# A change to a kernel

A Trainium2 kernel in raw Bass. Each change is traced through the code before it is run; then its result is given, and at the end why.

## The inputs

The reference program's inputs, by name, type and shape:

~~~text
x: float32 [2, 2048, 512]
cond_1024: float32 [2, 512]
L0_cond_Wx: float32 [512, 512]
L0_cond_Wh: float32 [512, 512]
L0_cond_b: float32 [512]
L0_ffn_w1: float32 [2048, 512]
L0_ffn_b1: float32 [2048]
L0_ffn_w2: float32 [512, 2048]
L0_ffn_b2: float32 [512]
~~~

## The kernel

This version passes the check below. Parts that the changes do not touch are left out, as marked.

~~~python
from contextlib import ExitStack
import concourse.bass as bass
from concourse import mybir
ALU = mybir.AluOpType
ACT = mybir.ActivationFunctionType
F32 = mybir.dt.float32
BF16 = mybir.dt.bfloat16
F16 = mybir.dt.float16
U16 = mybir.dt.uint16
I16 = mybir.dt.int16
I32 = mybir.dt.int32
AX_X = mybir.AxisListType.X
# ... lines 13 to 16 left out
KT = D // P
# ... lines 18 to 32 left out
GTOK = 512
NTOK = BATCH * T
GROUPS = NTOK // GTOK
# ... lines 36 to 48 left out
LAST = 4
# ... lines 50 to 54 left out
def tokens(g):
    return TOKENS[g]
# ... lines 57 to 64 left out
ORDER = (LAST, 3, 0, 1, 2, 5, 6, 7)
BY_QUARTERS = (1, 2, 3, 4, 5, 6, 7)
PLAIN = (0,)
HALF_F = FT // 2
FIRST_OWN = 5
# ... lines 70 to 81 left out
    before = [e for e in range(i) if FIRST_BANK[e] == FIRST_BANK[i]]
# ... lines 83 to 98 left out
HQ_RING = 8
# ... lines 100 to 107 left out
def rnn_ffn_program(nc, xT, h0T, wx, wh, bT, w1, b1T, w2, b2T, ident, yT):
    with ExitStack() as ctx:
# ... lines 110 to 170 left out
        def xb(n):
            return part(xb_at[n], KT * GTOK).rearrange("p (k t) -> p k t", k=KT)
# ... lines 173 to 178 left out
        def fetched_pair(g, f):
            at = places[SPILLED.index(g) * QUARTERS + f // QUARTERS] + f % QUARTERS * GTOK
            return part(at, 2 * GTOK).rearrange("p (e t) -> p e t", e=2)
        def kept_at(g, f):
            if g in SPILLED:
                return places[SPILLED.index(g) * QUARTERS + f // QUARTERS] + f % QUARTERS * GTOK
# ... lines 185 to 271 left out
        ones_set = sem("ones_set")
        wh_link = sem("wh_link")
        wh_split = sem("wh_split")
        w_link = sem("w_link")
        w1_turned = sem("w1_turned")
        w2_turned = sem("w2_turned")
        xw_acc = sem("xw_acc")
        xw_kept = sem("xw_kept")
        x_sums_ready = sem("x_sums_ready")
        wx_sums_ready = sem("wx_sums_ready")
        product = {n: sem(f"product{n}") for n in range(1, 8)}
        kept_p1 = sem("kept_p1")
        kept_p16 = sem("kept_p16")
        kept_p167 = sem("kept_p167")
        kept_10 = sem("kept_10")
        added_00 = sem("added_00")
        added_01 = sem("added_01")
        added_11 = sem("added_11")
        bits_set = sem("bits_set")
        guess_laid = sem("guess_laid")
        guess_z = sem("guess_z")
        guess_ready = sem("guess_ready")
        z_ready = sem("z_ready")
        sum_ready = sem("sum_ready")
        state_ready = sem("state_ready")
        fix_bits_set = sem("fix_bits_set")
        fixed_laid = sem("fixed_laid")
        fixed_z = sem("fixed_z")
        fixed_ready = sem("fixed_ready")
        error_ready = sem("error_ready")
        error_link = sem("error_link")
        fixed_copied = sem("fixed_copied")
        seams_moved = sem("seams_moved")
        stat_link = sem("stat_link")
        stat_ready = sem("stat_ready")
        stat_turned = sem("stat_turned")
        row_ready = sem("row_ready")
        stat_spread = sem("stat_spread")
        seams_judged = sem("seams_judged")
        seams_counted = sem("seams_counted")
        row_known = sem("row_known")
        row_spread = sem("row_spread")
        again_link = sem("again_link")
        q_again = sem("q_again")
        second_again = sem("second_again")
        scales_again = sem("scales_again")
        made_again = sem("made_again")
        kept_again = sem("kept_again")
        flag_ready = sem("flag_ready")
        flag_seen = sem("flag_seen")
        repair_begun = sem("repair_begun")
        sc_link = sem("sc_link")
        first_kept = sem("first_kept")
        q_ready = sem("q_ready")
        acc_ready = sem("acc_ready")
        first_acc = sem("first_acc")
        vector_kept = sem("vector_kept")
        half_ready = sem("half_ready")
        acc_seen = sem("acc_seen")
        acc_kept = sem("acc_kept")
        spare_kept = sem("spare_kept")
        kept_seen = sem("kept_seen")
        spilled = [sem(f"spilled{n}") for n in range(QUARTERS)]
        fetched = [sem(f"fetched{n}") for n in range(QUARTERS)]
        hid_ready = sem("hid_ready")
        hid_spread = sem("hid_spread")
        sums_scale_ready = sem("sums_scale_ready")
        scales1_ready = sem("scales1_ready")
        scales2_ready = sem("scales2_ready")
        relu_ready = sem("relu_ready")
        own_rounded = sem("own_rounded")
        own_ready = sem("own_ready")
        whole_made = sem("whole_made")
        whole_sums = sem("whole_sums")
        w2_sums = sem("w2_sums")
        quarter_made = sem("quarter_made")
        quarter_taken = sem("quarter_taken")
        last_tile_made = sem("last_tile_made")
        hq_used = sem("hq_used")
        y_acc = sem("y_acc")
# ... lines 352 to 358 stand in the diff
        xT_v = xT.rearrange("(k p) (g t) -> g p k t", p=P, t=GTOK)
        yT_v = yT.rearrange("(k p) (g t) -> g k p t", p=P, t=GTOK)
        xTk_v = xT.rearrange("(k p) (g t) -> g k p t", p=P, t=GTOK)
# ... lines 362 to 368 stand in the diff
            with engine.If(flag != 0):
                with engine.Fori(1, CHUNKS) as r:
                    again = load_flag(engine)
                    with engine.If(again != 0):
                        repair(r)
                then()
        def wx_part(c, r):
            return wx_sb[:, 2 * c:2 * c + 2, r * HALF:(r + 1) * HALF]
        def x_part(i, c, t):
            return x_in[:, X_ORDER[i], 2 * c:2 * c + 2, t * HALF:(t + 1) * HALF]
        def x_sum(i, n):
            if n == 3:
                return x_part(i, 0, 1)
            if i < GROUPS - 2:
                free = xw_area[:, X_ORDER[GROUPS - 2 + i % 2] * KT * GTOK:][:, 0:KT * GTOK]
            else:
                free = x_in[:, X_ORDER[i - (GROUPS - 2)]].rearrange("p k t -> p (k t)")
            at = (1, 2, 4).index(n) * 2 * HALF
            return free[:, at:at + 2 * HALF].rearrange("p (k t) -> p k t", k=2)
        def xw_part(i, r, t):
            first = X_ORDER[i] * SLOTS_PER_GROUP + t * (SLOTS_PER_GROUP // 2)
            return xw[:, first:first + SLOTS_PER_GROUP // 2, 2 * r:2 * r + 2, :]
        block = ctx.enter_context(nc.Block())
        @block.sync
        def _(sp):
            wx_v = wx.rearrange("(k p) n -> k p n", p=P)
            for k in range(KT):
                nc.sync.dma_start(wx_sb[:, k, :], wx_v[k]).then_inc(wx_in[k], 16)
            nc.sync.dma_start(b_sb[:, :], bT).then_inc(small_in, 16)
            nc.sync.dma_start(id32[:, :], ident).then_inc(small_in, 16)
            def load_x(i, par, first=False):
                if not first:
                    sp.wait_ge(x_landed[par], (i - 2) * 8 if par == 0 else (i - 1) * 8)
                nc.sync.dma_start(x_in[:, X_ORDER[i]], xT_v[X_ORDER[i]]).then_inc(x_landed[par], 16)
            def load_w(g, par, piece):
                sp.wait_ge(w_in_free, g + 1)
                nc.sync.dma_start(*piece).then_inc(w_landed[par], 16)
            def w1_piece(i, par):
                return w_in[:, par, :].rearrange("p (a d) -> p a d", a=4), w1_v[i]
            load_x(1, 1, first=True)
            load_w(0, 0, w1_piece(0, 0))
            load_x(2, 0, first=True)
            nc.sync.dma_start(wh_sb[:, :, :], wh.rearrange("(k p) n -> p k n", p=P)).then_inc(wh_in, 16)
            load_w(1, 1, w1_piece(1, 1))
            load_x(3, 1)
            load_x(4, 0)
            load_w(2, 0, w1_piece(2, 0))
            load_x(5, 1)
            load_w(3, 1, w1_piece(3, 1))
            load_x(6, 0)
            load_w(4, 0, (w_in[:, 0, :], w2_v[0]))
            load_x(7, 1)
            for i in range(5, GROUPS):
                load_w(i, i % 2, (w_in[:, i % 2, :], w2_v[i - 4]))
            sp.wait_ge(product[3], GROUPS - 1)
            sp.wait_ge(w_in_free, 2 + KT)
            for n in range(FT):
                nc.sync.dma_start_transpose(w1t[:, :, n * P:(n + 1) * P],
                                            w1_ints[:, n, :]).then_inc(w1_turned, 16)
            sp.wait_ge(w1_turned, 16 * FT)
            sp.wait_ge(w_in_free, 2 + 2 * KT)
            for i in range(KT):
                nc.sync.dma_start_transpose(w2t[:, :, i * P:(i + 1) * P],
                                            w2_ints[:, i, :]).then_inc(w2_turned, 16)
            piece = keep_words // QUARTERS
            per = PAIRS // QUARTERS
            for s, g in enumerate(SPILLED):
                for n in range(QUARTERS):
                    sp.wait_ge(acc_kept, ACC_RING + TURNS.index(g) * PAIRS + (n + 1) * per)
                    if s > 0:
                        sp.wait_ge(spilled[n], 16 * s)
                    at = STORED_AT[g] * keep_words + n * piece
                    nc.sync.dma_start(spill[s, :, n * piece:(n + 1) * piece],
                                      keep_flat[:, at:at + piece]).then_inc(spilled[n], 16)
            def quarters_to(g):
                return BY_QUARTERS.index(ORDER.index(g)) + 1
            def fetch(k):
                s, n = k // QUARTERS, k % QUARTERS
                if k < 2:
                    sp.wait_ge(relu_ready, PAIRS - len(OWN))
                    sp.wait_ge(own_ready, len(OWN))
                else:
                    held = 3 if k < 2 + QUARTERS else 0 if k < 2 + 2 * QUARTERS else 1
                    sp.wait_ge(quarter_made, 7 * quarters_to(held))
                sp.wait_ge(spilled[n], 16 * SPILL)
                if s > 0:
                    sp.wait_ge(fetched[n], 16 * s)
                nc.sync.dma_start(part(places[k], quarter_words),
                                  spill[s, :, n * piece:(n + 1) * piece]).then_inc(fetched[n], 16)
            def store(n):
                for d in range(KT):
                    sp.wait_ge(y_ready, Y_RING + n * KT + d + 1)
                    nc.sync.dma_start(yT_v[tokens(ORDER[n]), d], xb(n)[:, d]).then_inc(y_stored[d], 16)
            def store_last(n):
                def store_half(d, t):
                    cols = slice(t * HALF, (t + 1) * HALF)
                    nc.sync.dma_start(yT_v[tokens(ORDER[n]), d][:, cols],
                                      xb(n)[:, d, cols]).then_inc(y_stored[d], 16)
                sp.wait_ge(quarter_taken, TAKEN * len(BY_QUARTERS))
                for d in (2, 3):
                    store_half(d, 1)
                for d in range(2):
                    sp.wait_ge(y_ready, Y_RING + n * KT + d + 1)
                    nc.sync.dma_start(yT_v[tokens(ORDER[n]), d], xb(n)[:, d]).then_inc(y_stored[d], 16)
                for d in (2, 3):
# ... lines 474 to 484 stand in the diff
            sp.wait_ge(relu_ready, 1)
            sp.wait_ge(own_ready, 1)
            load_again(1)
# ... lines 488 to 513 stand in the diff
            for d in range(KT):
                sp.wait_ge(y_stored[d], 16 * GROUPS + (16 if d >= 2 else 0))
        @block.gpsimd
        def _(pool):
            nc.gpsimd.dma_start(states[:, 0, :, 0:BATCH], h0T).then_inc(h0_in, 16)
            nc.gpsimd.dma_start(b1_sb[:, :], b1T).then_inc(b12_in, 16)
            nc.gpsimd.dma_start(b2_sb[:, :], b2T).then_inc(b12_in, 16)
            nc.gpsimd.memset(ones[:, :], 1.0).then_inc(ones_set, 1)
            nc.gpsimd.memset(ones_col[:, :], 1.0).then_inc(ones_set, 1)
            def x_sums(i):
                pool.wait_ge(x_landed[i % 2], i * 8 + 8 * (i % 2))
                if i == GROUPS - 2:
                    pool.wait_ge(xw_acc, KT)
                elif i > 2:
                    pool.wait_ge(product[4], i - 2)
                if i == GROUPS - 1:
                    pool.wait_ge(product[3], 1)
                done = 4 * (i - 1)
                nc.gpsimd.tensor_tensor(x_sum(i, 1), x_part(i, 0, 1), x_part(i, 0, 0),
                                        ALU.subtract).then_inc(x_sums_ready, 1)
                pool.wait_ge(x_sums_ready, done + 1)
                nc.gpsimd.tensor_tensor(x_sum(i, 3), x_part(i, 1, 1), x_part(i, 0, 1),
                                        ALU.subtract).then_inc(x_sums_ready, 1)
                nc.gpsimd.tensor_tensor(x_sum(i, 2), x_part(i, 1, 1), x_sum(i, 1),
                                        ALU.subtract).then_inc(x_sums_ready, 1)
                pool.wait_ge(x_sums_ready, done + 3)
                nc.gpsimd.tensor_tensor(x_sum(i, 4), x_part(i, 1, 0), x_sum(i, 2),
# ... lines 541 to 550 stand in the diff
        def _(pe):
            pe.sem_inc(acc_kept, ACC_RING)
            pe.sem_inc(hq_used, HQ_RING)
            pe.sem_inc(y_ready, Y_RING)
            pe.sem_inc(y_half, 1)
            def idle_products(n, at, weights, source):
                for _ in range(n):
                    nc.tensor.matmul(bank[:, at, :], weights, source, start=True, stop=True)
            pe.wait_ge(idle_set, 1)
            idle_products(IDLE_START, 7, idle_in[:, 0:P], idle_in)
            def half_product(n, at, weights, x_half, first=False):
                for k in range(2):
                    for j in range(2):
                        mm = nc.tensor.matmul(bank[:, at, j * HALF:(j + 1) * HALF],
                                              weights[:, k, j * P:(j + 1) * P], x_half[:, k, :],
                                              start=(first and j == 0 and k == 0), stop=(k == 1),
                                              skip_group_check=True)
                    if k == 0 and n == GUESS_FROM:
                        for at_guess in range(4, 8):
                            idle = nc.tensor.matmul(bank[:, at_guess, 0:2 * COLS], idle_in[:, 0:P],
                                                    idle_in[:, 0:2 * COLS], start=True, stop=True)
                        idle.then_inc(bits_set, 1)
                    elif k == 0 and guess_of(n) is not None:
                        if guess_of(n) == STEPS - GUESS + 1:
                            pe.wait_ge(wh_split, 1)
                        guess_step(guess_of(n))
                return mm
            def guess_bank(s, j):
                return bank[:, 4 + 2 * (s % 2) + j // 2, (j % 2) * COLS:(j % 2) * COLS + SEAM]
            def guess_step(s):
                n = s - (STEPS - GUESS)
                pe.wait_ge(guess_laid, n)
                for j in range(KT):
                    for k in range(KT):
                        if j == 0 and k % 2 == 0:
                            pe.wait_ge(guess_ready, 2 * (n - 1) + k // 2 + 1)
                        mm = nc.tensor.matmul(guess_bank(s, j), wh_high[:, k, j * P:(j + 1) * P],
                                              guess[:, (n - 1) % 2, k, 0:SEAM], start=False,
                                              stop=(k == KT - 1), skip_group_check=True)
                    if j % 2 == 1:
                        mm.then_inc(guess_z, 1)
            def products(n, at, state, between=None):
                for j, k in MAIN_ORDER:
                    if j == 0:
                        pe.wait_ge(state_ready, n * KT + k + 1)
                    mm = nc.tensor.matmul(bank[:, at + j, 0:COLS], wh_sb[:, k, j * P:(j + 1) * P],
                                          state(k), start=(k == 0), stop=(k == KT - 1))
                    if k == KT - 1:
                        mm.then_inc(z_ready, 1)
                    if between is not None and (j, k) == (KT - 1, 1):
                        between()
            def main_pass(first, until=STEPS):
                with pe.Fori(0, until // 2) as half:
                    s = half * 2
                    for par in range(2):
                        if par == 1:
                            pe.wait_ge(kept_10, 2 * (GROUPS - 1))
                            pe.wait_ge(added_01, GROUPS - 1)
                        products(first + s + par, 4 - 4 * par, lambda k: states[:, s + par, k, :])
            def fix_step(t):
                def add(j, k):
                    at = 4 + 2 * (t % 2) + j // 2
                    first = (j % 2) * COLS
                    return nc.tensor.matmul(bank[:, at, first + BATCH:first + COLS],
                                            wh_high[:, k, j * P:(j + 1) * P],
                                            error_of(t - 1)[:, k, 0:SEAM], start=False,
                                            stop=(k == KT - 1), skip_group_check=True)
                pe.wait_ge(fixed_laid, t)
                pe.wait_ge(error_ready, 2 * t - 1)
                for j, k in ((0, 0), (1, 0), (0, 1), (1, 1), (2, 0), (3, 0)):
                    add(j, k)
                pe.wait_ge(error_ready, 2 * t)
                for j, k in ((0, 2), (0, 3), (1, 2), (1, 3)):
                    mm = add(j, k)
                mm.then_inc(fixed_z, 1)
                for j, k in ((2, 1), (2, 2), (2, 3), (3, 1), (3, 2), (3, 3)):
                    mm = add(j, k)
                mm.then_inc(fixed_z, 1)
            for k in range(KT):
                pe.wait_ge(wx_in[k], 16)
# ... lines 631 to 740 left out
            def unchecked_product(n, made):
                i, k = n // KT, n % KT
                mm = first_product(first_tile(i), k, q_first(k), FIRST_BANK[i])
                if i % 2 == 1 and k == KT - 1:
                    mm.then_inc(made, 1)
                elif i < KEPT_BESIDE and k == KT - 1 and made is acc_ready:
                    mm.then_inc(first_acc, 1)
            def wait_tile_kept(i):
                if i in BY_VECTOR:
                    pe.wait_ge(vector_kept, BY_VECTOR.index(i) + 1)
# ... lines 751 to 769 left out
            def first_pair(states_in, pair, made, last=False, between=None):
# ... lines 771 to 777 left out
                mm.then_inc(made, 1)
# ... lines 779 to 897 left out
            def quarter_product(at, weights, hidden_quarter, first=False):
# ... lines 899 to 905 left out
                mm.then_inc(quarter_made, 1)
            def split_product(at, weights, hidden_quarter, first=False, by_tile=False):
# ... lines 908 to 917 left out
                mm.then_inc(quarter_made, 1)
            def products_by_quarters(i):
                g = ORDER[BY_QUARTERS[i]]
                chain_at, plain_at, other_at = QUARTER_BANKS[i % 2]
                chain_product = quarter_product if i < len(BY_QUARTERS) - 1 else split_product
# ... lines 923 to 925 left out
                elif i > 1:
                    pe.wait_ge(y_ready, Y_RING + (BY_QUARTERS[i - 2] + 1) * KT)
# ... lines 928 to 944 left out
                if i < len(BY_QUARTERS) - 1:
# ... lines 946 to 948 left out
            for n in range(GROUPS):
                if n in BY_QUARTERS:
                    products_by_quarters(BY_QUARTERS.index(n))
                else:
                    second_products(PLAIN.index(n))
        @block.scalar
        def _(act):
            x0_v = xTk_v[X_ORDER[0]]
# ... lines 957 to 1152 left out
            for turn, g in enumerate(TURNS[:-1]):
# ... lines 1154 to 1156 left out
                staged = [s for s, h in enumerate(SPILLED)
                          if STORED_AT[h] == at and TURNS.index(h) < turn]
# ... lines 1159 to 1183 left out
            def ring_pair(i, f):
                g = ORDER[PLAIN[i]]
                if g in SPILLED:
                    act.wait_ge(fetched[f // QUARTERS], (SPILLED.index(g) + 1) * 16)
                act.wait_ge(hq_used, i * FT + f + 2)
                if g == LAST and f in HELD:
                    for e in range(2):
                        made = nc.scalar.activation(
                            hidden[:, (f + e) % HQ_RING, :], bank[:, (f + e) % 8, :], ACT.Relu,
                            bias=bias1[:, f + e:f + e + 1], scale=scale1[:, f + e:f + e + 1])
                else:
                    made = nc.scalar.activation(hidden[:, f % HQ_RING:f % HQ_RING + 2, :],
                                                hidden_source(g, f), ACT.Relu,
                                                scale=s_hid_inv[:, 0:1])
                made.then_inc(relu_ready, 1)
            def whole_pairs(i, first, end):
                g = ORDER[BY_QUARTERS[i]]
                for pair in range(first, end):
                    if g in SPILLED:
                        act.wait_ge(fetched[2 * pair // QUARTERS], (SPILLED.index(g) + 1) * 16)
# ... lines 1204 to 1213 left out
            for i in range(1, len(BY_QUARTERS)):
                whole_pairs(i, 0, PAIRS)
        @block.vector
        def _(dve):
# ... lines 1218 to 1416 left out
            def group_states(g):
                at = tokens(g) * (KT * GTOK)
                if tokens(g) < FIRST_GROUP:
# ... lines 1420 to 1574 left out
            for turn, g in enumerate(TURNS):
                if turn + AHEAD < GROUPS:
                    quantise_ahead(turn + AHEAD)
                for pair in range(LATE // 2 if g == LAST else PAIRS):
                    f = first_tile(2 * pair) if turn == 0 else 2 * pair
                    dve.wait_ge(acc_kept, ACC_RING + turn * PAIRS + pair + 1)
                    if turn == 0 and 2 * pair in BY_VECTOR:
                        dve.wait_ge(vector_kept, BY_VECTOR.index(2 * pair) + 1)
# ... lines 1583 to 1607 left out
            def output(i, tiles):
                n = PLAIN[i]
                for d in tiles:
# ... lines 1611 to 1615 left out
                    nc.vector.scalar_tensor_tensor(
                        out=xb(n)[:, d], in0=bank[:, 4 + d, :], scalar=s2_bits[:, d:d + 1],
                        in1=xb(n)[:, d], op0=ALU.mult, op1=ALU.add).then_inc(y_ready, 1)
            def ring_pair(i, f):
                g = ORDER[PLAIN[i]]
                if g in SPILLED:
                    dve.wait_ge(fetched[f // QUARTERS], (SPILLED.index(g) + 1) * 16)
# ... lines 1623 to 1646 left out
            def sum_1(i):
                g = ORDER[BY_QUARTERS[i]]
                dve.wait_ge(whole_made, i * PAIRS + PAIRS // 2)
                difference(g, 1, whole_part(g, 0, 1), whole_part(g, 0, 0))
            def sum_2(i):
                g = ORDER[BY_QUARTERS[i]]
# ... lines 1653 to 1655 left out
            def sum_3(i):
                g = ORDER[BY_QUARTERS[i]]
                difference(g, 3, whole_part(g, 1, 1), whole_part(g, 0, 1))
            def sum_4(i):
                g = ORDER[BY_QUARTERS[i]]
                dve.wait_ge(whole_sums, 4 * i + 2)
                difference(g, 4, whole_part(g, 1, 0), whole_sum(g, 2))
            def take(i, made, r, t, at, done, after):
                n = BY_QUARTERS[i]
                split = i == len(BY_QUARTERS) - 1 and made in (1, 3, 5, 7)
                if split and made == 7:
                    dve.wait_ge(last_tile_made, 1)
                else:
                    dve.wait_ge(quarter_made, 7 * i + made)
                if after > 0:
                    dve.wait_ge(quarter_taken, TAKEN * i + after)
                for j in range(2):
                    d = 2 * r + j
                    dve.wait_ge(xb_ready, n * KT + d + 1)
                    if split and made == 7 and j == 1:
                        dve.wait_ge(quarter_made, 7 * i + made)
                    block = xb(n)[:, d, t * HALF:(t + 1) * HALF]
# ... lines 1678 to 1703 left out
            for i in range(len(BY_QUARTERS)):
                chain_at, plain_at, other_at = QUARTER_BANKS[i % 2]
                more = i + 1 < len(BY_QUARTERS)
# ... lines 1707 to 1761 left out
~~~

## The check

Each version is built for the chip and then run in the instruction-level simulator with its race detector on. The run must end, and the outputs must be finite and agree with the reference within bounds. A version can fail by a data race, a semaphore race, a deadlock, NaN or inf, wrong values, a read of memory that it has not written, or a refusal by the build. The simulator fills memory that was never written with NaN and refuses most reads of bytes that still belong to an earlier tile.

## Change 1, to the kernel above

~~~diff
--- before.py
+++ after.py
@@ -352,7 +352,7 @@
         y_half = sem("y_half")
         y_ready = sem("y_ready")
         xb_landed = [[sem(f"xb_landed{n}_{k}") for k in range(KT)]
-                     for n in range(2 + GROUPS - FIRST_OWN)]
+                     for n in range(4 + GROUPS - FIRST_OWN)]
         xb_begun = sem("xb_begun")
         xb_ready = sem("xb_ready")
         y_stored = [sem(f"y_stored{k}") for k in range(KT)]
@@ -362,7 +362,7 @@
         w1_v = w1.rearrange("(i a p) d -> i p a d", a=4, p=P)
         w2_v = w2.rearrange("(i p) f -> i p f", p=P)
         def landed_of(n):
-            return xb_landed[n % 2 if n < FIRST_OWN else 2 + n - FIRST_OWN]
+            return xb_landed[n if n < 4 else 2 if n == 4 else n - 1]
         def load_flag(engine):
             return engine.value_load(redo_flag[:, :], min_val=0, max_val=P)
         def while_flagged(engine, flag, repair, then):
@@ -474,11 +474,7 @@
                     sp.wait_ge(y_ready, Y_RING + n * KT + d + 1)
                     store_half(d, 0)
             def load_again(n):
-                if n >= FIRST_OWN:
-                    sp.wait_ge(quarter_made, 7 * (quarters_to(1) if n < GROUPS - 1 else quarters_to(2)))
                 for d in range(KT):
-                    if 1 < n < FIRST_OWN:
-                        sp.wait_ge(y_stored[d], (n - 1) * 16)
                     nc.sync.dma_start(xb(n)[:, d], xTk_v[tokens(ORDER[n]), d]).then_inc(landed_of(n)[d], 16)
             sp.wait_ge(acc_ready, GROUPS * PAIRS)
             load_again(0)
@@ -488,26 +484,20 @@
             fetch(0)
             fetch(1)
             store(0)
-            load_again(2)
             store(1)
-            load_again(3)
             fetch(2)
             fetch(3)
             store(2)
-            load_again(4)
-            store(3)
-            load_again(5)
             fetch(4)
             fetch(5)
             fetch(6)
+            store(3)
             fetch(7)
             fetch(8)
-            load_again(6)
             store(4)
             fetch(9)
             fetch(10)
             fetch(11)
-            load_again(7)
             store(5)
             store(6)
             store_last(GROUPS - 1)
@@ -541,10 +531,21 @@
                                         ALU.subtract).then_inc(x_sums_ready, 1)
             for i in range(1, GROUPS):
                 x_sums(i)
+            def load_again(n):
+                if n >= FIRST_OWN:
+                    made = BY_QUARTERS.index(ORDER.index(1 if n < GROUPS - 1 else 2)) + 1
+                    pool.wait_ge(quarter_made, 7 * made)
+                for d in range(KT):
+                    if n < FIRST_OWN:
+                        pool.wait_ge(y_stored[d], (n - 1) * 16)
+                    nc.gpsimd.dma_start(xb(n)[:, d], xTk_v[tokens(ORDER[n]), d]).then_inc(
+                        landed_of(n)[d], 16)
             pool.wait_ge(scales2_ready, 1)
             for n in range(GROUPS):
+                if n > 1:
+                    load_again(n)
                 for d in range(KT):
-                    pool.wait_ge(landed_of(n)[d], n // 2 * 16 + 16 if n < FIRST_OWN else 16)
+                    pool.wait_ge(landed_of(n)[d], 32 if n == 4 else 16)
                     nc.gpsimd.tensor_scalar(xb(n)[:, d], xb(n)[:, d], bq2[:, d:d + 1], None,
                                             ALU.add).then_inc(xb_ready, 1)
         @block.tensor
~~~

### Trace

1. The diff, hunk by hunk.
 - `xb_landed` grows from `2 + GROUPS - FIRST_OWN` = 5 lists to 7, each of KT semaphores.
 - `landed_of(n)` becomes `n if n < 4 else 2 if n == 4 else n - 1`.
 - On sync, `load_again` loses its `quarter_made` and `y_stored[d]` waits.
 - On sync, the calls for n = 2 to 7 go, and `store(3)` moves behind `fetch(6)`.
 - On gpsimd, a new `load_again(n)` carries those waits and DMAs, called for n > 1 ahead of the bias add. The add's threshold becomes `32 if n == 4 else 16`.

2. Lists and indices. GROUPS is 8: `X_ORDER[GROUPS - 2 + i % 2]` and the eight entries of `ORDER` agree. n = 0 to 7 map to lists 0, 1, 2, 3, 2, 4, 5, 6. The highest index is 6 of 7 lists, so nothing is out of range. KT is 4 (store_last uses d in 0, 1, 2, 3), so 8 semaphores are added. The Trainium skill gives 256 semaphores per NeuronCore. The printed names, with the lists at four each, come to roughly 130 after the change; some are declared in left-out lines, so the exact total cannot be formed, but 8 more is small growth.

3. Is a landed count ambiguous? n = 0 and 1 load on sync into lists 0 and 1, each with a threshold of 16 and no second load. List 2 takes n = 2 and n = 4, both from gpsimd. The gpsimd stream issues load 2, executes `pool.wait_ge(landed_of(n)[d], ...)` at 16 for all d, does the adds, handles n = 3, and only then reaches load 4. Load 4 cannot add to the count until 16 has been seen, so 32 means load 4. Lists 3, 4, 5 and 6 have one load each. These counts are exact.

4. Operands. The DMA has the same `xb(n)[:, d]` and `xTk_v[tokens(ORDER[n]), d]` as the sync version, which ran on a queue where a cast is not allowed. A gpsimd DMA may copy HBM to SBUF. `xb_ready` order is unchanged, because the adds stay on gpsimd in order of n.

5. Do the moved waits stop the machine? For n = 5 and 6, `ORDER.index(1)` = 3 and `BY_QUARTERS.index(3) + 1` = 3, threshold 21. For n = 7, `ORDER.index(2)` = 4, giving 4 and threshold 28. The old `quarters_to` gave the same. Reaching 21 needs PE turns i = 0 to 2, which are n = 1 to 3. Their outputs need `xb_ready` up to n = 3, which gpsimd supplied before it reached n = 5. Reaching 28 needs i = 3, n = 4, also supplied earlier.

6. Sync order. `fetch(4)` and `fetch(5)` wait for `7 * quarters_to(3)` = 7. `fetch(6)` waits for group 0: `ORDER.index(0)` = 2, so 14, which is turns i = 0 and 1. The printed wait in PE, `Y_RING + (BY_QUARTERS[i - 2] + 1) * KT` for i > 1, is on vector's output, not on stores. So `store(3)` behind `fetch(6)` closes no printed cycle. `store(2)` is ahead of it, and load 4 needs only stores 0 to 2. No deadlock shows in the printed lines.

7. Do own-place loads 5 to 7 collide with fetches? They keep the `quarter_made` thresholds that freed their places. `xb_at` and `places` are left out, so their disjointness cannot be added up. In the old order too, no wait on a fetch's landing stood before these loads on sync.

8. The `y_stored` waits. Load n for n = 2, 3, 4 waits for `(n - 1) * 16`, that is 16, 32, 48. The increments are sync's `nc.sync.dma_start(yT_v[tokens(ORDER[n]), d], xb(n)[:, d]).then_inc(y_stored[d], 16)`.
 Old order on sync: `store(0)`, then `load_again(2)` waiting for 16, then `store(1)`, `load_again(3)` waiting for 32, `store(2)`, `load_again(4)` waiting for 48, `store(3)`. At each wait the only DMAs issued on that semaphore were those counted, because the next store stood behind the wait in the same stream.
 New order on sync: `store(0)`, `store(1)`, `fetch(2)`, `fetch(3)`, `store(2)`, with no wait on `y_stored` between them.

9. Can `store(1)` be issued before gpsimd has passed its wait for 16? `store(1)` for d = 0 waits for `y_ready >= Y_RING + 5`. Vector's `take` for n = 1 waits for `quarter_made` and for `xb_ready` at `KT + d + 1`, at most 8. Gpsimd made those 8 increments in its n = 0 and n = 1 trips, before `load_again(2)`. So nothing printed behind `store(1)` depends on load 2 or on the wait for 16. Vector's `output` for n = 0 and the takes for n = 1 also name no store in their own waits.

10. Does the queue order the two increments instead? Stores 0 and 1 for a given d are both DMAs on sync's queue with a semaphore of their own column, `y_stored[d]`. The Trainium skill's DMA page says that completion is not FIFO per issuing engine and that two DMAs in flight on one semaphore can fill each other's count, so a threshold of 16 may pass before the first has fully finished. The increment of `store(1)` is therefore able to contribute to the wait for 16. `fetch(0)` and `fetch(1)` precede `store(0)`, so they do not separate the two.

11. The next trips repeat it. Load 3 waits for 32. `store(2)` needs `xb_ready` up to 12, which gpsimd gives in its n = 2 trip, before load 3's wait. `store(2)` also stands behind `fetch(2)` and `fetch(3)`, which wait for `quarter_made` 7 and for `fetched`/`spilled` counts, none tied to `y_stored`. Load 4 waits for 48, and `store(3)` needs only `xb_ready` up to 16, given in the n = 3 trip. All three thresholds can be met by a later store.

12. What hangs on the count? The wait stands before a write of `xb(n)`, and the threshold covers stores through n - 2, which points to reuse of that store's slot; `xb_at` itself is left out. If the count were filled by `store(1)`, load 2 could write bytes that `store(0)` still reads. On a typical schedule a whole turn of products lies between the stores, so the values would likely come out right. The ordering, though, is missing. The printed code is otherwise strict on this: `load_x` waits for `x_landed[par]` before a second DMA on it, and the spills wait for `spilled[n]` at `16 * s` before the next.
 The last waits, `16 * GROUPS` plus 16 for d >= 2, count every store and so stay exact.

13. Weighing. The landed lists, operands, thresholds and wait graph close. What remains is `pool.wait_ge(y_stored[d], (n - 1) * 16)` on gpsimd against stores on sync that no longer wait their turn. Since step 9 finds no chain from that wait to the next store, the fault is present on every schedule as a missing order, and a race detector would meet it at the semaphore before any overlap of bytes. The forecast is a semaphore race, with a data race on the reused slot second.

Verdict before the run: it fails with a semaphore race (chance of passing: 24 in 100).

### Result

The version failed with a semaphore race.

~~~text
SemaphoreRace: SP (I-171) increments semaphore 242:y_stored0 from 16 to 32 and is not ordered after Pool (I-351)'s wait for it >= 16, which can be met by SP (I-163) (incremented it to 16) and also by this update: on hardware the wait may pass after either.
~~~

## Trying a fix

Steps 8 to 10 found it: SP I-171 is store(1)'s d = 0 DMA, SP I-163 store(0)'s, Pool I-351 the n = 2 load's wait for 16. Step 11's waits for 32 and 48 match. Before stores 1 to 3, sync must await the counted stores.

~~~diff
--- before.py
+++ after.py
@@ -458,4 +458,6 @@
             def store(n):
                 for d in range(KT):
+                    if 0 < n < 4:
+                        sp.wait_ge(y_stored[d], n * 16)
                     sp.wait_ge(y_ready, Y_RING + n * KT + d + 1)
                     nc.sync.dma_start(yT_v[tokens(ORDER[n]), d], xb(n)[:, d]).then_inc(y_stored[d], 16)
~~~

Stores 1, 2 and 3 now follow sync waits for 16, 32 and 48, so each increment comes after those that the matching gpsimd wait counts; later stores follow in program order. Each new wait needs only earlier stores on sync, so no cycle arises, and no semaphore is added. The loads stay on gpsimd. The remaining risk is a hidden data race in the left-out places behind loads 5 to 7, though their `quarter_made` waits remain. Chance of passing: 85 in 100.

The patched version passed the check.

The run confirms the cure for the check; the patched version was not run on a chip. The loads stay on gpsimd. The sync waits are one cure, not the only one: a store ordered after gpsimd's wait, or a semaphore of its own for each counted store, would also meet the rule. It gives up two stores in flight in one column for n = 1 to 3, and sync stands at `y_stored` again. No other printed place needs mending. The data race that the forecast feared in left-out places did not show.

## Why change 1 failed

A later increment is safe if it is ordered after the wait, or after the increments that the wait counts. The rule rests on the Trainium skill's DMA page: increments of two DMAs in flight can fill one count. Before the change, `load_again` waited in sync's own stream, ahead of the next store. On a chip, load 2 could overwrite bytes that `store(0)` still reads, if it uses that store's slot; `xb_at` is left out, and no chip run is shown.

The trace in hindsight. The forecast was right, and steps 8 to 10 decided it. Two side remarks are false, with QUARTERS taken as 4, and neither bears on the verdict. Step 7 says that no wait on a fetch's landing stood before loads 5 to 7 on sync; that holds for load 5 only, since `fetch(4)` and later fetches wait with `sp.wait_ge(fetched[n], 16 * s)` and stood ahead of `load_again(6)` and `load_again(7)`. Step 11 gives `fetch(2)` and `fetch(3)` a `fetched` wait; their s is 0, so they wait for `quarter_made` and `spilled` only. Step 9's claim that output and takes wait for no store rested partly on left-out lines; the message supports it for `store(1)`'s d = 0 DMA. Steps 2 and 7 left the semaphore total and the disjointness of `places` open; the patched version settles both for the check. The second fault of step 12, a load over a store's slot, is absent there, since 16 then means that `store(0)` finished.

To carry over. When a wait for a count moves to another engine, check whether it also held back the next increment of that semaphore; if that increment is ordered neither after the moved wait nor after the increments that the wait counts, it can meet the wait in their place.
